# A change to a kernel

A Trainium2 kernel in raw Bass. Each change is traced through the code before it is run; then its result is given, and at the end why.

## The inputs

From the reference program:

~~~python
kernel_name = 'mk_macaron_d2_jaxref_r4_a55e92'
~~~

The reference program's inputs, by name, type and shape:

~~~text
L0_attn_x: float32 [8, 1024, 256]
L0_attn_W_qkv: float32 [256, 768]
L0_attn_W_o: float32 [256, 256]
L0_ffn_W_r: float32 [256, 256]
L0_ffn_W_k: float32 [256, 256]
L0_ffn_W_v: float32 [256, 256]
L0_ffn_mu_r: float32 [256]
L0_ffn_mu_k: float32 [256]
L1_attn_Wq: float32 [256, 256]
L1_attn_Wk: float32 [256, 256]
L1_attn_Wv: float32 [256, 256]
L1_attn_Wo: float32 [256, 256]
L1_ffn_W: float32 [256, 256]
L1_ffn_Wp: float32 [64, 256]
L1_ffn_bp: float32 [64]
L1_ffn_sim: float32 [64, 4]
L1_ffn_temp: float32 [1]
L1_ffn_Wd0: float32 [1, 256]
L1_ffn_Wu0: float32 [256, 1]
L1_ffn_Wd1: float32 [2, 256]
L1_ffn_Wu1: float32 [256, 2]
L1_ffn_Wd2: float32 [4, 256]
L1_ffn_Wu2: float32 [256, 4]
L1_ffn_Wd3: float32 [8, 256]
L1_ffn_Wu3: float32 [256, 8]
~~~

## The kernel

This version passes the check below. Parts that the changes do not touch are left out, as marked.

~~~python
import math
from contextlib import ExitStack
import numpy as np
import concourse.bass as bass
from concourse import mybir
F32 = mybir.dt.float32
F32R = mybir.dt.float32r
I32 = mybir.dt.int32
BF16 = mybir.dt.bfloat16
ALU = mybir.AluOpType
ACT = mybir.ActivationFunctionType
AX = mybir.AxisListType.X
P = 128
B, T, D = 8, 1024, 256
NB = B
H, DK = 16, 16
NT = T // P
KT = D // P
NP2 = NT // 2
CH = 512
NC = T // CH
G = 4
NG = H // G
HP = 32
PROJ = 64
RANKS = (1, 2, 4, 8)
NR = sum(RANKS)
NE = len(RANKS)
# ... lines 29 to 37 left out
def rope_table():
    inv = (1.0 / np.float32(10000.0) ** (np.arange(0, DK, 2, dtype=np.float32) / np.float32(DK))).astype(np.float32)
    freqs = np.outer(np.arange(T, dtype=np.float32), inv).astype(np.float32)
    emb = np.concatenate([freqs, freqs], -1)
    cos, sin = np.cos(emb), np.sin(emb)
    return np.stack([cos[:, 0::2].T, cos[:, 1::2].T, -sin[:, 0::2].T, sin[:, 1::2].T], axis=1).astype(np.float32)
def macaron(nc, a, out):
    ctx = ExitStack()
    with ctx:
        def sb(name, shape, dt=F32):
            return ctx.enter_context(nc.sbuf_tensor(name, shape, dt))
        def sem(name):
            return ctx.enter_context(nc.semaphore(name))
# ... lines 51 to 57 stand in the diff
        mu = sb("mu", [P, 2, 2, KT])
        bpb = sb("bpb", [P, PROJ])
        bsb = sb("bsb", [P, NE])
        first = sb("first", [P, NE])
        ident = sb("ident", [P, P])
        identb = sb("identb", [P, P], BF16)
# ... lines 64 to 70 stand in the diff
        vpad = sb("vpad", [P, NT, H, HP])
        stq = [sb(f"stq{i}", [P, G, T], F32R)[:] for i in range(2)]
        stk = [sb(f"stk{i}", [P, G, T], F32R)[:] for i in range(2)]
        stats = sb("stats", [P, NT, 6])
        mv = sb("mv", [P, NT, 2])
        varep = sb("varep", [P, NT])
        rstd = sb("rstd", [P, NT])
        ntmp = sb("ntmp", [P, 2 * H])
        small = sb("small", [P, 16, NT * NE])
        mhalf = sb("mhalf", [P, NE])
        mxa = sb("mxa", [P, 2, G * NT])
        mxb = sb("mxb", [P, 2, G * NT // 2])
# ... lines 83 to 85 left out
        with nc.sbuf_tensor("arena", [P, 74 * KB], F32) as arena:
            pass
        sb("under_third", [P, 32 * KB])
        third = [sb(n, [P, G, T], F32R)[:] for n in ("stq2", "stk2")]
        sb("over_third", [P, 10 * KB])
        def ar(at, *shape):
            n = math.prod(shape)
            v = arena[:, at * KB:at * KB + n]
            names = "abcd"[:len(shape)]
            return v.rearrange(f"p ({' '.join(names)}) -> p {' '.join(names)}", **dict(zip(names[1:], shape[1:]))) if len(shape) > 1 else v
        xm = [ar(0, KT, T), ar(8, KT, T)]
        kact = ar(16, KT, T)
        th = ar(24, NT, D)
        prod = ar(32, 2, 2, D)
        xns = [ar(at, NT, D) for at in (64, 64, 40, 64, 64, 32)]
# ... lines 101 to 111 stand in the diff
        pexp = ar(8, NPX, 2, CH)
        rhi = ar(32, 2, 2, CH)
        rlo = ar(40, 2, 2, CH)
        ra = ar(48, 2, 2, CH)
        rb = ar(56, 2, 2, CH)
        ytok = ar(64, NT, D)
        stq.append(third[0])
        stk.append(third[1])
        yT1 = ar(8, KT, T)
        ypv = ar(0, 2, CH)
        yrec = ar(4, NC, G, G)
        projb = ar(0, NT, PROJ)
# ... lines 124 to 130 left out
        rsim = ar(22, 16, NE)
        rbp = ar(23, P)
        kmean = ar(24, KT, H)
        ones = ar(25, P)
        bank = [ctx.enter_context(nc.psum_tensor(f"bank{i}", [P, 2 * CH], F32)) for i in range(4)]
        def ps(i, n=1):
            return bank[i // 2][:, (i % 2) * CH:(i % 2) * CH + n * CH]
        mm = nc.tensor.matmul
        w_in, w_mem, w_pool, w_norm = sem("w_in"), sem("w_mem"), sem("w_pool"), sem("w_norm")
        w_tr, w_cp, w_dve, w_act, w_ps2 = sem("w_tr"), sem("w_cp"), sem("w_dve"), sem("w_act"), sem("w_ps2")
        rope_d = nc.inline_tensor(rope_table(), name="rope_table").ap()
# ... lines 142 to 148 stand in the diff
                n = 0
                def load(dst, src):
# ... lines 151 to 163 stand in the diff
                    load(rawd[r0:r0 + r], a[f"L1_ffn_Wd{e}"])
                    for j in range(4):
                        load(rawu[:, :, j, r0:r0 + r], a[f"L1_ffn_Wu{e}"].rearrange("(k p) r -> p k r", p=P))
                    r0 += r
                for m, w in enumerate((a["L0_ffn_mu_k"], a["L0_ffn_mu_r"])):
                    load(mu[:, m, 0, :], w.rearrange("(k p) -> p k", p=P))
                load(bpb[:], a["L1_ffn_bp"].partition_broadcast(P))
                load(rsim[0:PROJ, 0], a["L1_ffn_sim"])
                load(rsim[0:PROJ, 1, 0:1], a["L1_ffn_temp"].partition_broadcast(PROJ))
                load(rsim[0:PROJ, 2, 0:1], a["L1_ffn_bp"].rearrange("(p o) -> p o", o=1))
# ... lines 174 to 193 stand in the diff
                select(ident[:], ALU.not_equal, 1.0, 0, [[-1, P]], 1).then_inc(w_pool, 1)
# ... lines 195 to 206 stand in the diff
                nc.gpsimd.tensor_tensor(rsim[0:PROJ, 5], rsim[0:PROJ, 5], mhalf[0:PROJ, 0:NE], ALU.pow).then_inc(w_norm, 1)
# ... lines 208 to 214 stand in the diff
                            src = raw[:, m, o, k * P:(k + 1) * P]
                            last = nc.tensor.transpose(ps(m)[:, k * D + o * P:k * D + (o + 1) * P], src, ident[:])
                    last.then_inc(w_tr, 1)
                for k in range(KT):
                    nc.tensor.transpose(ps(7)[:, k * PROJ:(k + 1) * PROJ], rawp[0:PROJ, k * P:(k + 1) * P],
                                        ident[0:PROJ, 0:PROJ])
                    nc.tensor.transpose(ps(7)[:, 128 + 16 * k:144 + 16 * k], rawd[0:16, k * P:(k + 1) * P],
                                        ident[0:16, 0:16])
                    last = nc.tensor.transpose(ps(7)[:, 160 + k * P:160 + (k + 1) * P],
                                               rawu[:, k].rearrange("p j r -> p (j r)"), ident[:])
# ... lines 225 to 233 left out
                mm(ps(2)[0:PROJ, 0:NE], ones[0:PROJ, 0:PROJ], rsim[0:PROJ, 3], start=True, stop=True).then_inc(w_ps2, 1)
# ... lines 235 to 237 left out
                mm(ps(4)[:, 0:NE], rbp[0:PROJ, :], rsim[0:PROJ, 6], start=True, stop=True).then_inc(w_ps2, 1)
# ... lines 239 to 243 left out
            def _(dve):
                dve.wait_ge(w_in, 16 * NLOAD)
                nc.vector.tensor_scalar(mu[:, :, 1, :], mu[:, :, 0, :], -1.0, 1.0, ALU.mult, ALU.add).then_inc(w_dve, 1)
                nc.vector.tensor_scalar(rsim[0:PROJ, 4, 1:2], rsim[0:PROJ, 1, 0:1], math.log(1.0 / 0.01), None,
                                        ALU.min).then_inc(w_dve, 1)
                nc.vector.tensor_tensor(rsim[0:PROJ, 3], rsim[0:PROJ, 0], rsim[0:PROJ, 0], ALU.mult).then_inc(w_dve, 1)
# ... lines 250 to 261 left out
                nc.vector.tensor_copy(wup[:], ps(7)[:, 160:160 + D])
                dve.wait_ge(w_tr, 9)
                nc.vector.tensor_copy(wo1[:].rearrange("p k c -> p (k c)"), ps(0))
                dve.wait_ge(w_ps2, 1)
                nc.vector.tensor_copy(rsim[0:PROJ, 5], ps(2)[0:PROJ, 0:NE]).then_inc(w_dve, 1)
                dve.wait_ge(w_act, 1)
                dve.wait_ge(w_norm, 2)
                nc.vector.scalar_tensor_tensor(out=rsim[0:PROJ, 7], in0=rsim[0:PROJ, 0], scalar=rsim[0:PROJ, 4, 0:1],
# ... lines 270 to 276 stand in the diff
                nc.vector.tensor_copy(bsb[:], ps(4)[:, 0:NE])
                wk = wqkv[:, :, D:2 * D].rearrange("p k (h d) -> p k h d", h=H)
                for k in range(KT):
                    nc.vector.reduce_sum(kmean[:, k], wk[:, k], AX).then_inc(w_dve, 1)
                dve.wait_ge(w_dve, 9)
                for k in range(KT):
                    nc.vector.scalar_tensor_tensor(out=wk[:, k], in0=kmean[:, k].unsqueeze(2).broadcast_to([P, H, DK]),
                                                   scalar=-1.0 / DK, in1=wk[:, k], op0=ALU.mult, op1=ALU.add)
                for s in (*stq[:2], *stk[:2]):
                    nc.vector.memset(s[MROW:P].bitcast(F32), 0.0).then_inc(w_dve, 1)
                dve.wait_ge(w_dve, 13)
                for s in stk[:2]:
                    nc.vector.memset(s[MROW:MROW + 2].bitcast(F32), 1.0)
# ... lines 290 to 296 stand in the diff
        max_in = [s[f"mrow{i}"] for i in range(NST)]
        halves_out = [s["halves0"], s["halves1"]]
        x_in = [s["x_in0"], s["x_in1"]]
        with nc.Fori(0, NB) as it:
            with nc.Block() as block:
                nsteps = [0]
                def rsqrt(y, v, tmp):
# ... lines 304 to 313 left out
                def ln_dve(n, c):
                    if n:
                        nc.vector.wait_ge(s["x_upd"], NP2 * (n - 1) + 2 * c + 2)
# ... lines 317 to 325 left out
                    nc.vector.tensor_scalar(varep[:, ts], mv[:, ts, 1], EPS, None, ALU.add).then_inc(s["ln_vareps"], 1)
                    nc.vector.wait_ge(s["ln_vareps"], NC * n + c + 1)
                    rsqrt(rstd[:, ts], varep[:, ts], ntmp[:, 0:4])
                    for t in range(4 * c, 4 * c + 4):
                        nc.vector.tensor_scalar(xns[n][:, t], x[:, t], mv[:, t, 0:1], rstd[:, t:t + 1], ALU.subtract,
                                                ALU.mult).then_inc(s["xn_done"], 1)
# ... lines 332 to 339 left out
                def ln_act(n, c):
                    for k in range(KT):
                        nc.scalar.wait_ge(s["xT_ps"], 4 * n + 2 * c + k + 1)
                        nc.scalar.copy(xnT[:, k, PAD + CH * c:PAD + CH * (c + 1)], ps(2 * c + k)).then_inc(s["xT"], 1)
# ... lines 344 to 347 left out
                def ffn_pool(f, n):
                    for c in range(NC):
                        xT_ready(nc.gpsimd, n, c)
                        for k in range(KT):
                            nc.gpsimd.tensor_scalar(xm[1][:, k, c * CH:(c + 1) * CH],
                                                    xnT[:, k, PAD - 1 + c * CH:PAD - 1 + (c + 1) * CH], mu[:, 1, 1, k:k + 1],
                                                    zcol[:], ALU.mult, ALU.add).then_inc(s["mix_r"], 1)
                def ffn_dve(f, n):
                    for c in range(NC):
                        for m in range(2):
                            for k in range(KT):
                                nc.vector.wait_ge(s[("mix_k", "mix_r")[m]], 4 * f + 2 * c + k + 1)
                                nc.vector.scalar_tensor_tensor(out=xm[m][:, k, c * CH:(c + 1) * CH],
                                                               in0=xnT[:, k, PAD + c * CH:PAD + (c + 1) * CH],
                                                               scalar=mu[:, m, 0, k:k + 1], in1=xm[m][:, k, c * CH:(c + 1) * CH],
                                                               op0=ALU.mult, op1=ALU.add).then_inc(s["mix"], 1)
                    for p in range(NP2):
                        nc.vector.wait_ge(s["th_done"], NP2 * f + p + 1)
                        nc.vector.wait_ge(s["o_ps"], NP2 * f + p + 1)
                        nc.vector.scalar_tensor_tensor(out=prod[:, p % 2].rearrange("p t c -> p (t c)"),
                                                       in0=th[:, 2 * p:2 * p + 2].rearrange("p t c -> p (t c)"), scalar=1.0, in1=ps(4 + p),
                                                       op0=ALU.add, op1=ALU.mult).then_inc(s["prod_done"], 1)
                        nc.vector.wait_ge(s["prod_done"], NP2 * f + p + 1)
                        xv = x[:, 2 * p:2 * p + 2]
                        nc.vector.scalar_tensor_tensor(out=xv, in0=prod[:, p % 2], scalar=0.25, in1=xv, op0=ALU.mult,
                                                       op1=ALU.add).then_inc(s["x_upd"], 1)
# ... lines 374 to 398 left out
                def ffn_act(f, n):
                    for c in range(NC):
# ... lines 401 to 405 left out
                        for m in range(KT):
                            nc.scalar.wait_ge(s["kT_ps"], 4 * f + 2 * c + m + 1)
                            nc.scalar.activation(kact[:, m, c * CH:(c + 1) * CH], ps(4 + 2 * c + m), ACT.Relu).then_inc(s["relu_done"], 1)
# ... lines 409 to 412 left out
                        for p in (2 * c, 2 * c + 1):
                            nc.scalar.wait_ge(s["r_ps"], NP2 * f + p + 1)
                            nc.scalar.activation(th[:, 2 * p:2 * p + 2].rearrange("p t c -> p (t c)"), ps(p), ACT.Tanh,
                                                 scale=0.5).then_inc(s["th_done"], 1)
                def lin_pe():
                    for c in range(NC):
                        ln_pe(1, c)
                        xT_ready(nc.tensor, 1, c)
                        for m in range(KT):
                            for k in range(KT):
                                last = mm(ps(4 + 2 * c + m), wqkv[:, k, m * P:(m + 1) * P],
                                          xnT[:, k, PAD + c * CH:PAD + (c + 1) * CH], start=k == 0, stop=k == KT - 1)
# ... lines 425 to 482 stand in the diff
                            ready(2 * p + i)
                            for g in range(kn):
                                last = mm(ps(b0 + p)[:, i * D:(i + 1) * D], yt[:, g, (2 * p + i) * P:(2 * p + i + 1) * P], w[:, g],
                                          start=g == 0, stop=g == kn - 1)
                        last.then_inc(s["oproj_ps"], 1)
                def attn_out_dve(n, ln, b0):
                    for p in range(NP2):
                        nc.vector.wait_ge(s["oproj_ps"], NP2 * n + p + 1)
                        xv = x[:, 2 * p:2 * p + 2]
                        nc.vector.tensor_tensor(xv, xv, ps(b0 + p).rearrange("p (t c) -> p t c", t=2), ALU.add).then_inc(s["x_upd"], 1)
                        if p % 2:
                            ln_dve(ln, p // 2)
                def lin_act():
                    for c in range(NC):
                        ln_act(1, c)
                        for m in range(KT):
                            nc.scalar.wait_ge(s["q_ps"], 2 * c + m + 1)
                            nc.scalar.copy(qT[:, m, c * CH:(c + 1) * CH], ps(4 + 2 * c + m)).then_inc(s["qT_done"], 1)
                    for p in range(NP2):
                        nc.scalar.wait_ge(s["kv_ps"], p + 1)
                        if p >= 2:
# ... lines 504 to 527 stand in the diff
                        nc.vector.reduce_sum(kvar[:, p % 2].rearrange("p t h -> p (t h)"),
                                             ksq[:, p % 2].rearrange("p t (h d) -> p (t h) d", h=H), AX).then_inc(s["kvar_done"], 1)
                        nc.vector.wait_ge(s["kvar_done"], p + 1)
                        v = kvar[:, p % 2].rearrange("p t h -> p (t h)")
# ... lines 532 to 558 stand in the diff
                        if t % 4 == 0:
                            ln_pe(n, t // 4)
                        xT_ready(nc.tensor, n, t // 4)
                        for k in range(KT):
                            last = mm(ps(4 + t // 4)[:, (t % 4) * RS:(t % 4) * RS + RW], xnT[:, k, tok(t)], wroute[:, k],
                                      start=k == 0, stop=k == KT - 1)
                        if t % 4 == 3:
                            last.then_inc(s["rt_ps"], 1)
                    for t in range(NT):
                        for k in range(KT):
                            mm(ps(t // 2)[:, (t % 2) * D:(t % 2 + 1) * D], xnT[:, k, tok(t)], wf1[:, k], start=k == 0 and t % 2 == 0,
# ... lines 570 to 575 left out
                    for t in range(NT):
                        last = mm(ps(t // 2)[:, (t % 2) * D:(t % 2 + 1) * D], dgT[0:NR, t], wup[0:NR], start=False, stop=True,
                                  skip_group_check=True)
                        if t % 2:
                            last.then_inc(s["base_ps"], 1)
                def exp_act(g, n):
# ... lines 582 to 588 left out
                    nc.scalar.copy(dgT[0:NR].rearrange("p q c -> p (q c)"), ps(6, 2)[0:NR, :]).then_inc(s["dgT_done"], 1)
                RSTEPS = 18
                def exp_dve(g, n):
# ... lines 592 to 636 left out
                    for p in range(NP2):
                        nc.vector.wait_ge(s["base_ps"], NP2 * g + p + 1)
                        xv = x[:, 2 * p:2 * p + 2]
                        nc.vector.scalar_tensor_tensor(out=xv, in0=ps(p).rearrange("p (t c) -> p t c", t=2), scalar=0.5, in1=xv,
                                                       op0=ALU.mult, op1=ALU.add).then_inc(s["x_upd"], 1)
# ... lines 642 to 649 left out
                PER = 3
# ... lines 651 to 653 left out
                EARLY = 9
                def spread(g, i):
                    at = PER * i + (EARLY if g == 0 else 0)
# ... lines 657 to 680 left out
                def ring_free(*unit):
                    if ring[unit] >= RB:
                        nc.tensor.wait_ge(s["ring_used"], ring[unit] - RB + 1)
                def ring_filled(*unit):
                    nc.vector.wait_ge(s["ring_full"], ring[unit] + 1)
                def sm_sync():
                    sp = nc.sync
                    sp.wait_ge(s["x_upd"], 4 * NP2)
                    sp.dma_start(ropet[:].rearrange("p a t -> p (a t)"),
                                 rope_d.rearrange("i a t -> i (a t)").unsqueeze(1).broadcast_to([DK // 2, H, 4 * T])).then_inc(s["rope_in"], 16)
                    for u in range(2 * NC):
# ... lines 692 to 694 left out
                        sp.wait_ge(s["rope_hi"], u + 1)
                        sp.dma_start(dst[0].rearrange("o r t -> r o t")[:, :, cs], rhi[:, u % 2]).then_inc(halves_out[u % 2], 16)
                        sp.wait_ge(s["rope_lo"], u + 1)
                        sp.dma_start(dst[1].rearrange("o r t -> r o t")[:, :, cs], rlo[:, u % 2]).then_inc(halves_out[u % 2], 16)
                    for i in range(2):
                        sp.wait_ge(halves_out[i], 16 * 2 * NC)
                    for g in range(NG):
                        b = g % NST
                        if g == NST - 1:
                            sp.wait_ge(s["third_rows"], 3)
                        if g >= NST:
                            max_rows(g - NST)
                            max_rows(g - NST + 1)
                            sp.wait_ge(s["t_ps"], NTU * (g - NST + 1))
                            sp.wait_ge(max_in[b], 32 * (g // NST))
                        sp.dma_start(stq[b][MROW:MROW + 2].bitcast(F32).rearrange("p h t -> p (h t)"), zero_d).then_inc(stack_in[b], 16)
                        def rows(dram, half, n):
                            v = dram.rearrange("s o (i h) t -> (s o i) (h t)", h=H)
                            return v[DK * half:DK * (half + n), G * T * g:G * T * (g + 1)]
                        for st, r, src in ((stq[b], 0, rows(q_d, 0, 2)), (stq[b], 2, rows(q_d, 0, 2)), (stk[b], 0, rows(k_d, 0, 2)),
                                           (stk[b], 2, rows(k_d, 1, 1)), (stk[b], 3, rows(k_d, 0, 1))):
                            n = src.shape[0]
                            sp.dma_start(st[DK * r:DK * r + n].bitcast(F32).rearrange("p h t -> p (h t)"), src).then_inc(stack_in[b], 16)
                    for g in range(NG - NST + 1, NG):
                        max_rows(g)
                def max_rows(g):
                    nc.sync.wait_ge(s["ring_used"], ring["m", g, 0] + 1)
# ... lines 722 to 724 left out
                def sm_pe():
                    for c in range(NC):
                        ln_pe(4, c)
                        xT_ready(nc.tensor, 4, c)
                        for qk, w in enumerate((wq1, wk1)):
                            u = 2 * c + qk
                            if u >= 2:
                                nc.tensor.wait_ge(s["rope_ab"], 3 * (u - 1))
# ... lines 733 to 736 left out
                            last.then_inc(s["qk_ps"], 1)
                    for p in range(NP2):
# ... lines 739 to 741 left out
                        last.then_inc(s["v1_ps"], 1)
                    def score(g, i):
# ... lines 744 to 753 left out
                        last.then_inc(s["ring_full"], 1)
                    def max_transpose(g):
                        nc.tensor.wait_ge(s["mx_comb"], g + 1)
                        ring_free("m", g, 0)
                        nc.tensor.transpose(ring_bank("m", g, 0)[0:G * NT, 0:P], mxa[:, g % 2], ident[:]).then_inc(s["ring_full"], 1)
# ... lines 759 to 770 left out
                    def values(g, i):
# ... lines 772 to 780 left out
                        for j in range(G):
                            last = mm(ps(4)[HP * j:HP * (j + 1), CH - n:CH], vpad[:, kb, G * g + j], pexp[:, (u - 1 + j // 2) % NPX, j % 2, 0:n],
                                      start=kb == 0, stop=kb == 4 * c + 3, tile_position=(0, HP * j))
                        last.then_inc(s["pv_done"], 1)
                    def y_transpose(g, c):
                        yu = NC * g + c
                        nc.tensor.wait_ge(s["ypv_done"], yu + 1)
                        ring_free("y", g, c)
                        for b in range(4):
                            last = nc.tensor.transpose(ring_bank("y", g, c)[:, b * P:(b + 1) * P], ypv[:, yu % 2, b * P:(b + 1) * P], ident[:])
                        last.then_inc(s["ring_full"], 1)
                    for i in range(NSU):
# ... lines 793 to 798 stand in the diff
                    for u in range(NTU * NG + 2):
                        g, i = divmod(u, NTU)
                        if u + 1 < NTU * NG:
                            tscore(*divmod(u + 1, NTU))
                        if g + 1 < NG:
                            for k in spread(g, i)[:2]:
                                score(g + 1, k)
                        if u % 2 and u >= 3:
                            values(*divmod(u - 2, NTU))
                        if g + 1 < NG:
# ... lines 809 to 817 left out
                    nc.tensor.wait_ge(s["exp_done"], NTU * NG)
                    for c in range(NC):
                        nc.tensor.wait_ge(s["ring_used"], ring["y", NG - 1, c] + 1)
# ... lines 821 to 827 left out
                def sm_dve():
                    nc.vector.wait_ge(s["rope_in"], 16)
                    def low_half(u):
                        nc.vector.wait_ge(s["rope_hi"], u + 1)
                        if u >= 2:
                            nc.vector.wait_ge(halves_out[u % 2], 32 * (u // 2))
                        nc.vector.tensor_tensor(rlo[:, u % 2].bitcast(F32R), ra[:, u % 2], rhi[:, u % 2], ALU.subtract).then_inc(s["rope_lo"], 1)
                    for u in range(2 * NC):
                        c = u // 2
                        cs = slice(c * CH, (c + 1) * CH)
                        nc.vector.wait_ge(s["qk_ps"], u + 1)
                        if u >= 2:
                            low_half(u - 2)
                            nc.vector.wait_ge(s["rope_lo"], u - 1)
                        src = ps(4 + 2 * (u % 2), 2).rearrange("p (o c) -> p o c", o=2)
                        nc.vector.tensor_tensor(ra[:, u % 2], src, ropet[:, 0:2, cs], ALU.mult).then_inc(s["rope_ab"], 1)
                        for o in range(2):
                            nc.vector.tensor_tensor(rb[:, u % 2, o], src[:, 1 - o], ropet[:, 2 + o, cs], ALU.mult).then_inc(s["rope_ab"], 1)
                    for u in (2 * NC - 2, 2 * NC - 1):
                        low_half(u)
                    def maxima(g, i):
# ... lines 849 to 851 left out
                        nc.vector.reduce_max(dst, ring_bank("s", g, i)[:, 0:k1 - k0], AX).then_inc(s["ring_used"], 1)
                    def combine(g):
                        nc.vector.wait_ge(s["ring_used"], ring["s", g, NSU - 1] + 1)
                        late = mxa[:, g % 2].rearrange("p (h q) -> p h q", h=G)[:, :, NT // 2:NT]
                        nc.vector.tensor_tensor(late, late, mxb[:, g % 2].rearrange("p (h q) -> p h q", h=G), ALU.max).then_inc(s["mx_comb"], 1)
                    def negate(g):
# ... lines 858 to 861 left out
                        nc.vector.tensor_scalar(mhi[:, g % 2], mt, -1.0, None, ALU.mult).then_inc(s["m_hl"], 1)
                        nc.vector.wait_ge(s["m_hl"], g + 1)
                        nc.vector.scalar_tensor_tensor(out=mlo[:, g % 2], in0=mt, scalar=-1.0,
                                                       in1=mhi[:, g % 2].bitcast(F32), op0=ALU.mult,
                                                       op1=ALU.subtract).then_inc(s["ring_used"], 1)
                    def finish(g, c):
# ... lines 868 to 870 left out
                        nc.vector.reciprocal(yrec[:, yu % 2], yt[:, :, :, DK]).then_inc(s["y_rec"], 1)
                        nc.vector.wait_ge(s["y_rec"], yu + 1)
                        nc.vector.tensor_tensor(ytok[:, 4 * c:4 * c + 4, G * DK * g:G * DK * (g + 1)].rearrange("p b (j d) -> p b j d", j=G),
                                                yt[:, :, :, 0:DK], yrec[:, yu % 2].unsqueeze(3).broadcast_to([P, 4, G, DK]),
                                                ALU.mult).then_inc(s["ring_used"], 1)
# ... lines 876 to 896 left out
                def sums_out(g, c):
                    nc.scalar.wait_ge(s["pv_done"], (NTU * g + (8 if c == 0 else NTU)) // 2)
                    if NC * g + c >= 2:
                        nc.scalar.wait_ge(s["ring_full"], ring["y", g - 1, c] + 1)
                    nc.scalar.copy(ypv[:, c], ps(4)).then_inc(s["ypv_done"], 1)
                def sm_act():
                    for c in range(NC):
                        ln_act(4, c)
                    for u in range(2 * NC):
                        nc.scalar.wait_ge(s["rope_r"], u + 1)
                        if u >= 2:
                            nc.scalar.wait_ge(halves_out[u % 2], 32 * (u // 2))
                        nc.scalar.copy(rhi[:, u % 2].bitcast(F32R), ra[:, u % 2]).then_inc(s["rope_hi"], 1)
                    for p in range(NP2):
                        nc.scalar.wait_ge(s["v1_ps"], p + 1)
                        nc.scalar.copy(vpad[:, 2 * p:2 * p + 2, :, 0:DK],
                                       ps(p).rearrange("p (t h d) -> p t h d", t=2, h=H)).then_inc(s["v1_done"], 1)
                    for g in range(NG):
                        for i, (c, kb, hp) in enumerate(tunits):
# ... lines 916 to 920 left out
                            nc.scalar.activation(pexp[:, u % NPX, :, 0:n], ps(2 * (u % 2), 2).rearrange("p (j c) -> p j c", j=2)[:, :, 0:n],
                                                 ACT.Exp, scale=DK ** -0.5).then_inc(s["exp_done"], 1)
# ... lines 923 to 926 left out
                    for c in range(NC):
                        for k in range(KT):
                            nc.scalar.wait_ge(s["yT1_ps"], 2 * c + k + 1)
                            nc.scalar.copy(yT1[:, k, c * CH:(c + 1) * CH], ps(2 + k)).then_inc(s["yT1_done"], 1)
                def sm_pool():
                    for u in range(2 * NC):
                        c, qk = u // 2, u % 2
                        nc.gpsimd.wait_ge(s["rope_ab"], 3 * (u + 1))
                        nc.gpsimd.tensor_tensor(ra[:, u % 2], ra[:, u % 2], rb[:, u % 2], ALU.add).then_inc(s["rope_r"], 1)
                    nc.gpsimd.wait_ge(s["rope_lo"], 2 * NC)
                    for h in halves_out:
                        nc.gpsimd.wait_ge(h, 16 * 2 * NC)
                    for st in (stq[2], stk[2]):
                        nc.gpsimd.memset(st[MROW:P].bitcast(F32), 0.0).then_inc(s["third_rows"], 1)
                    nc.gpsimd.wait_ge(s["third_rows"], 2)
                    nc.gpsimd.memset(stk[2][MROW:MROW + 2].bitcast(F32), 1.0).then_inc(s["third_rows"], 1)
                    for g in range(NG):
                        for i in DIAG:
# ... lines 945 to 947 left out
                            nc.gpsimd.affine_select(out=v, in_=v, compare_op=ALU.is_ge, fill=0.0, base=0, pattern=[[0, 2], [1, P]],
                                                    channel_multiplier=-1).then_inc(s["causal_done"], 1)
# ... lines 950 to 952 left out
                def _(sp):
                    for c in range(NC):
                        sp.dma_start(x[:, 4 * c:4 * c + 4], chunk(a["L0_attn_x"], c)).then_inc(x_in[c], 16)
                    sm_sync()
                    for c in range(NC):
                        sp.wait_ge(s["x_upd"], 5 * NP2 + 2 * c + 2)
                        sp.dma_start(chunk(out, c), x[:, 4 * c:4 * c + 4]).then_inc(s["x_out"], 16)
                    sp.wait_ge(s["x_out"], 16 * NC)
# ... lines 961 to 1011 left out
~~~

## The check

Each version is built for the chip and then run in the instruction-level simulator with its race detector on. The run must end, and the outputs must be finite and agree with the reference within bounds. A version can fail by a data race, a semaphore race, a deadlock, NaN or inf, wrong values, a read of memory that it has not written, or a refusal by the build. The simulator fills memory that was never written with NaN and refuses most reads of bytes that still belong to an earlier tile. The race detector takes semaphore waits and drains, with what follows from them, as order. Queue order serves between TensorE's matmuls and transposes, except in the row-tile case below; on another engine it does not order a compute instruction's write after an earlier compute instruction's read, whatever the distance. It also counts as data races, when nothing orders them, two engines on one PSUM bank and 32-partition quadrant, reads included; two matmuls from different row tiles of one tiling mode into one bank and quadrant; and two Pool instructions in which different Q7 cores both read or both write the same 16 partitions, the cores being counted from each operand's start partition. A wait on an engine's compute instruction covers its earlier compute instructions. Most reads of SBUF or PSUM bytes last written under another tensor's name are refused, padding included.

## Change 1, to the kernel above

~~~diff
--- before.py
+++ after.py
@@ -51,7 +51,7 @@
         wr0, wk0, wv0, wq1, wk1, wv1, wf1 = (
             sb(n, [P, KT, D]) for n in ("wr0", "wk0", "wv0", "wq1", "wk1", "wv1", "wf1"))
         wqkv = sb("wqkv", [P, KT, 3 * D])
-        wo0 = sb("wo0", [P, NG, D])
+        wo0 = sb("wo0", [P, KT, D])
         wo1 = sb("wo1", [P, KT, D])
         wroute = sb("wroute", [P, KT, RW])
         wup = sb("wup", [P, D])
@@ -64,7 +64,8 @@
         maskneg = sb("maskneg", [P, P], BF16)
         mask01 = sb("mask01", [P, P])
         hmask = sb("hmask", [P, H // KT])
-        smask = sb("smask", [P, H // KT, HP])
+        pmask = sb("pmask", [P, 2])
+        bdmask = sb("bdmask", [P, H // KT, DK])
         zcol = sb("zcol", [P, 1])
         x = sb("x", [P, NT, D])
         xnT = sb("xnT", [P, KT, PAD + T])
@@ -101,11 +102,11 @@
         qT = ar(0, KT, T)
         khT = ar(8, KT, T)
         kh = ar(16, NT, D)
-        qbd = ar(24, 2, H, P)
-        scm = ar(40, G, CH)
+        qbd = ar(24, KT, 2, T)
+        scm = [ar(40, G, CH), ar(64, G, CH)]
         ksq = ar(48, 2, 2, D)
-        ssb = ar(52, 2, NG, P)
-        yT = ar(56, NG, T)
+        ssb = ar(52, 2, KT, P)
+        yT = ar(54, KT, T)
         kvar = ar(72, 2, 2, H)
         krs = ar(73, 2, 2, H)
         ropet = ar(0, 4, T)
@@ -142,7 +143,7 @@
         q_d = nc.dram_tensor("q_halves", (2, 2, P, T), F32).ap()
         k_d = nc.dram_tensor("k_halves", (2, 2, P, T), F32).ap()
         zero_d = nc.inline_tensor(np.zeros((2, G * T), np.float32), name="zero_rows").ap()
-        NLOAD = 8 + 1 + G + 1 + NE * 5 + 2 + 1 + 3
+        NLOAD = 8 + 1 + 1 + 1 + NE * 5 + 2 + 1 + 3
         with nc.allow_non_contiguous_dma(reason="small weights, once"), nc.Block() as block:
             @block.sync
             def _(sp):
@@ -151,13 +152,12 @@
                     nonlocal n
                     sp.dma_start(dst, src).then_inc(w_in, 16)
                     n += 1
-                sp.wait_ge(w_mem, 3)
+                sp.wait_ge(w_mem, 2)
                 for i, w in enumerate((a["L0_ffn_W_r"], a["L0_ffn_W_k"], a["L0_ffn_W_v"], a["L1_attn_Wq"], a["L1_attn_Wk"],
                                        a["L1_attn_Wv"], a["L1_ffn_W"], a["L1_attn_Wo"])):
                     load(raw[:, i], w.rearrange("(k p) c -> p k c", p=P))
                 load(wqkv[:], a["L0_attn_W_qkv"].rearrange("(k p) c -> p k c", p=P))
-                for j in range(G):
-                    load(wo0[HP * j:HP * j + DK], a["L0_attn_W_o"].rearrange("(g j d) o -> j d g o", g=NG, j=G)[j])
+                load(wo0[:], a["L0_attn_W_o"].rearrange("(k p) c -> p k c", p=P))
                 load(rawp[0:PROJ], a["L1_ffn_Wp"])
                 r0 = 0
                 for e, r in enumerate(RANKS):
@@ -174,20 +174,17 @@
                 assert n == NLOAD, n
             @block.gpsimd
             def _(pool):
-                nc.gpsimd.memset(wo0[:], 0.0).then_inc(w_mem, 1)
                 nc.gpsimd.memset(rawu[:], 0.0).then_inc(w_mem, 1)
                 nc.gpsimd.memset(rawd[:], 0.0).then_inc(w_mem, 1)
-                for t, v in ((ident, 0.0), (identb, 0.0), (maskneg, 0.0), (mask01, 1.0), (hmask, 1.0), (smask, 0.0),
-                             (ones, 1.0)):
+                for t, v in ((ident, 0.0), (identb, 0.0), (maskneg, 0.0), (mask01, 1.0), (hmask, 1.0), (ones, 1.0)):
                     nc.gpsimd.memset(t[:], v).then_inc(w_pool, 1)
                 nc.gpsimd.memset(xnT[:, :, 0:PAD], 0.0)
                 nc.gpsimd.memset(zcol[:], 0.0)
-                nc.gpsimd.memset(vpad[:], 1.0)
+                nc.gpsimd.memset(vpad[:], 0.0)
                 nc.gpsimd.memset(mhalf[:], -0.5)
                 for e in range(NE):
                     nc.gpsimd.memset(first[:, e:e + 1], float(NE - e))
-                pool.wait_ge(w_pool, 7)
-                nc.gpsimd.memset(smask[:, :, 0:DK], 1.0).then_inc(w_pool, 1)
+                pool.wait_ge(w_pool, 6)
                 def select(t, op, fill, base, pattern, cm):
                     return nc.gpsimd.affine_select(out=t, in_=t, compare_op=op, fill=fill, base=base,
                                                    pattern=pattern, channel_multiplier=cm)
@@ -195,12 +192,9 @@
                 select(identb[:], ALU.not_equal, 1.0, 0, [[-1, P]], 1).then_inc(w_pool, 1)
                 select(maskneg[:], ALU.is_ge, MASKED, 0, [[-1, P]], 1).then_inc(w_pool, 1)
                 select(mask01[:], ALU.is_ge, 0.0, 0, [[1, P]], -1).then_inc(w_pool, 1)
-                pool.wait_ge(w_pool, 8)
-                for t, pat in ((hmask[:], [[-DK, H // KT]]), (smask[:], [[-DK, H // KT], [0, HP]])):
-                    neg = [[-s, c] for s, c in pat]
-                    select(t, ALU.is_ge, 0.0, 0, pat, 1).then_inc(w_pool, 1)
-                    pool.wait_ge(w_pool, 13 if t is not None and len(pat) == 1 else 15)
-                    select(t, ALU.is_ge, 0.0, DK - 1, neg, -1).then_inc(w_pool, 1)
+                select(hmask[:], ALU.is_ge, 0.0, 0, [[-DK, H // KT]], 1).then_inc(w_pool, 1)
+                pool.wait_ge(w_pool, 11)
+                select(hmask[:], ALU.is_ge, 0.0, DK - 1, [[DK, H // KT]], -1).then_inc(w_pool, 1)
                 pool.wait_ge(w_dve, 4)
                 nc.gpsimd.tensor_scalar(rsim[0:PROJ, 5], rsim[0:PROJ, 5], 1e-24, None, ALU.max).then_inc(w_norm, 1)
                 pool.wait_ge(w_norm, 1)
@@ -208,7 +202,7 @@
             @block.tensor
             def _(pe):
                 pe.wait_ge(w_in, 16 * NLOAD)
-                pe.wait_ge(w_pool, 9)
+                pe.wait_ge(w_pool, 7)
                 for m in range(7):
                     for k in range(KT):
                         for o in range(KT):
@@ -270,7 +264,9 @@
                                                in1=rsim[0:PROJ, 5], op0=ALU.mult, op1=ALU.mult).then_inc(w_dve, 1)
                 dve.wait_ge(w_dve, 5)
                 nc.vector.tensor_copy(rsim[0:PROJ, 6], rsim[0:PROJ, 7]).then_inc(w_dve, 1)
-                dve.wait_ge(w_pool, 7)
+                dve.wait_ge(w_pool, 12)
+                nc.vector.reduce_sum(pmask[:], hmask[:].rearrange("p (i a) -> p a i", a=2), AX)
+                nc.vector.tensor_copy(bdmask[:], hmask[:].unsqueeze(2).broadcast_to([P, H // KT, DK]))
                 nc.vector.tensor_scalar(rbp[0:PROJ, :], ones[0:PROJ, :], rsim[0:PROJ, 2, 0:1], None, ALU.mult).then_inc(w_dve, 1)
                 dve.wait_ge(w_ps2, 2)
                 nc.vector.tensor_copy(wroute[:, :, PROJ + NR:RW], ps(3)[:, 0:16].rearrange("p (k c) -> p k c", k=KT)[:, :, 0:NE])
@@ -290,7 +286,7 @@
         names = ("x_in0 x_in1 x_out ln_stats ln_aggr ln_vareps newton xn_done xT_ps xT mix_k mix_r mix kT_ps relu_done kact_done r_ps th_done o_ps "
                  "prod_done x_upd q_ps qT_done qbd_done kv_ps ksq_done v_done kvar_done kvar_eps kh_done khT_ps khT_done "
                  "sc_ps sc_masked y_ps yT_done st_ps state_done oproj_ps rt_ps rt_step rt_act dgT_ps dgT_done base_ps "
-                 "rope_in qk_ps rope_ab rope_r rope_hi rope_lo halves0 halves1 stack0 stack1 stack2 third_rows v1_ps v1_done ring_full ring_used mx_comb "
+                 "lin_zero sm_one k_done v_scaled sc_copied sc_sel rope_in qk_ps rope_ab rope_r rope_hi rope_lo halves0 halves1 stack0 stack1 stack2 third_rows v1_ps v1_done ring_full ring_used mx_comb "
                  "m_hl mrow0 mrow1 mrow2 t_ps exp_done causal_done pv_done ypv_done y_rec yT1_ps yT1_done").split()
         s = {n: sem(n) for n in names}
         stack_in = [s[f"stack{i}"] for i in range(NST)]
@@ -425,58 +421,69 @@
                             last.then_inc(s["q_ps"], 1)
                     for p in range(NP2):
                         if p >= 2:
-                            nc.tensor.wait_ge(s["kh_done"], p - 1)
-                            nc.tensor.wait_ge(s["v_done"], p - 1)
+                            nc.tensor.wait_ge(s["k_done"], p - 1)
+                            nc.tensor.wait_ge(s["v_scaled"], p - 1)
                         for i in range(2):
                             for k in range(KT):
                                 last = mm(ps(2 * (p % 2) + i), xnT[:, k, tok(2 * p + i)], wqkv[:, k, D:3 * D], start=k == 0,
                                           stop=k == KT - 1)
                         last.then_inc(s["kv_ps"], 1)
                     for t in range(NT):
-                        nc.tensor.wait_ge(s["kh_done"], t // 2 + 1)
+                        nc.tensor.wait_ge(s["k_done"], t // 2 + 1)
                         nc.tensor.wait_ge(s["qT_done"], 2 * (t // 4) + 2)
                         for k in range(KT):
                             last = nc.tensor.transpose(ps(4 + 2 * (t // 4) + k)[:, (t % 4) * P:(t % 4 + 1) * P],
                                                        kh[:, t, k * P:(k + 1) * P], ident[:])
                             if t % 4 == 3:
                                 last.then_inc(s["khT_ps"], 1)
-                    nc.tensor.wait_ge(s["v_done"], NP2)
+                    nc.tensor.wait_ge(s["lin_zero"], 1)
+                    nc.tensor.wait_ge(s["v_scaled"], NP2)
                     def scores(t):
                         nc.tensor.wait_ge(s["khT_done"], 2 * (t // 4) + 2)
-                        for g in range(NG):
-                            u = NG * t + g
-                            nc.tensor.wait_ge(s["qbd_done"], KT * t + g // 2 + 1)
-                            if u >= 2:
-                                nc.tensor.wait_ge(s["sc_masked"], u - 1)
-                            mm(ps(u % 2), khT[:, g // 2, t * P:(t + 1) * P],
-                               qbd[:, t % 2, G * g:G * g + G], start=True, stop=True).then_inc(s["sc_ps"], 1)
+                        nc.tensor.wait_ge(s["qbd_done"], 4 * (t // 4) + 4)
+                        for k in range(KT):
+                            for r in range(G):
+                                if t and k == 0:
+                                    nc.tensor.wait_ge(s[("sc_masked", "sc_copied")[r // 2]], 2 * (t - 1) + r % 2 + 1)
+                                rows = slice(HP * r, HP * (r + 1))
+                                last = mm(ps(r)[:, k * D:(k + 1) * D], khT[rows, k, t * P:(t + 1) * P],
+                                          qbd[rows, k, :, t * P:(t + 1) * P], start=k == 0, stop=k == KT - 1,
+                                          skip_group_check=True)
+                                if k == KT - 1:
+                                    last.then_inc(s["sc_ps"], 1)
                     scores(0)
                     for t in range(NT):
                         if t < NT - 1:
                             if t:
                                 nc.tensor.wait_ge(s["state_done"], t)
-                            for g in range(NG):
-                                last = mm(ps(4)[:, g * P:(g + 1) * P], kh[:, t, (g // 2) * P:(g // 2 + 1) * P],
-                                          vpad[:, t, G * g:G * g + G], start=t == 0 and g == 0, stop=t == NT - 2,
+                            else:
+                                nc.tensor.wait_ge(s["khT_done"], 4)
+                            for k in range(KT):
+                                last = mm(ps(4)[:, k * P:(k + 1) * P], kh[:, t, k * P:(k + 1) * P],
+                                          vpad[:, t, 8 * k:8 * k + 8, 0:DK], start=t == 0 and k == 0, stop=t == NT - 2,
                                           skip_group_check=True)
                             last.then_inc(s["st_ps"], 1)
-                        y = ps(2 + t % 2)
+                            scores(t + 1)
+                        y = ps(5 + t % 2)
                         if t >= 2:
                             nc.tensor.wait_ge(s["yT_done"], t - 1)
-                        for g in range(NG):
-                            if t:
-                                nc.tensor.wait_ge(s["state_done"], t)
-                                mm(y[:, g * P:(g + 1) * P], ssb[:, (t - 1) % 2, g], qT[:, g // 2, t * P:(t + 1) * P], start=True,
+                        if t:
+                            nc.tensor.wait_ge(s["state_done"], t)
+                            for k in range(KT):
+                                mm(y[:, k * P:(k + 1) * P], ssb[:, (t - 1) % 2, k], qT[:, k, t * P:(t + 1) * P], start=k == 0,
                                    stop=False, skip_group_check=True)
-                            nc.tensor.wait_ge(s["sc_masked"], NG * t + g + 1)
-                            for j in range(G):
-                                last = mm(y[HP * j:HP * (j + 1), g * P:(g + 1) * P], vpad[:, t, G * g + j],
-                                          scm[:, g, j * P:(j + 1) * P], start=t == 0, stop=True, skip_group_check=True,
-                                          tile_position=(0, HP * j))
+                        nc.tensor.wait_ge(s["sc_masked"], 2 * t + 2)
+                        nc.tensor.wait_ge(s["sc_sel"], 2 * t + 2)
+                        vrow = vpad[:, t].rearrange("p h c -> p (h c)")
+                        for k in range(KT):
+                            for o in range(2):
+                                for r in range(G):
+                                    at = HP * (8 * k + 2 * r + o) - DK * o
+                                    last = mm(y[HP * r:HP * (r + 1), k * P:(k + 1) * P], vrow[:, at:at + HP],
+                                              scm[t % 2][:, r, (2 * k + o) * P:(2 * k + o + 1) * P], start=t == 0 and k == 0 and o == 0,
+                                              stop=o == 1, skip_group_check=True, tile_position=(0, HP * r))
                         last.then_inc(s["y_ps"], 1)
-                        if t < NT - 1:
-                            scores(t + 1)
-                    attn_out_pe(0, yT, wo0, NG, 4, lambda t: nc.tensor.wait_ge(s["yT_done"], t + 1))
+                    attn_out_pe(0, yT, wo0, KT, 4, lambda t: nc.tensor.wait_ge(s["yT_done"], (t + 1 if t < 2 else NT)))
                 def attn_out_pe(n, yt, w, kn, b0, ready):
                     for p in range(NP2):
                         for i in range(2):
@@ -504,24 +511,40 @@
                             nc.scalar.wait_ge(s["kvar_done"], p - 1)
                         kv = ps(2 * (p % 2), 2).rearrange("p (t c) -> p t c", t=2)
                         nc.scalar.activation(ksq[:, p % 2], kv[:, :, 0:D], ACT.Square).then_inc(s["ksq_done"], 1)
-                        nc.scalar.copy(vpad[:, 2 * p:2 * p + 2, :, 0:DK],
-                                       kv[:, :, D:2 * D].rearrange("p t (h d) -> p t h d", h=H)).then_inc(s["v_done"], 1)
+                        nc.scalar.copy(kh[:, 2 * p:2 * p + 2], kv[:, :, 0:D]).then_inc(s["k_done"], 1)
                     for c in range(NC):
                         for k in range(KT):
                             nc.scalar.wait_ge(s["khT_ps"], 2 * c + k + 1)
                             nc.scalar.copy(khT[:, k, c * CH:(c + 1) * CH], ps(4 + 2 * c + k)).then_inc(s["khT_done"], 1)
+                    def raw_scores(t):
+                        for i in range(2):
+                            nc.scalar.wait_ge(s["sc_ps"], G * t + 3 + i)
+                            if t >= 2:
+                                nc.scalar.wait_ge(s["y_ps"], t - 1)
+                            nc.scalar.copy(scm[t % 2][:, 2 + i], ps(2 + i)).then_inc(s["sc_copied"], 1)
+                    raw_scores(0)
                     for t in range(NT):
+                        if t + 1 < NT:
+                            raw_scores(t + 1)
                         nc.scalar.wait_ge(s["y_ps"], t + 1)
-                        nc.scalar.copy(yT[:, :, t * P:(t + 1) * P], ps(2 + t % 2).rearrange("p (g c) -> p g c", g=NG)).then_inc(s["yT_done"], 1)
+                        nc.scalar.copy(yT[:, :, t * P:(t + 1) * P], ps(5 + t % 2)[:, 0:D].rearrange("p (k c) -> p k c", k=KT)).then_inc(s["yT_done"], 1)
                 def lin_pool():
+                    nc.gpsimd.memset(vpad[:, :, :, DK:DK + 1], 0.0).then_inc(s["lin_zero"], 1)
                     nc.gpsimd.wait_ge(s["x_upd"], NP2)
+                    for c in range(NC):
+                        for k in range(KT):
+                            nc.gpsimd.wait_ge(s["qT_done"], 2 * c + k + 1)
+                            for o in range(2):
+                                nc.gpsimd.tensor_scalar(qbd[:, k, o, c * CH:(c + 1) * CH], qT[:, k, c * CH:(c + 1) * CH],
+                                                        pmask[:, o:o + 1], zcol[:], ALU.mult, ALU.add).then_inc(s["qbd_done"], 1)
                     for t in range(NT):
-                        nc.gpsimd.wait_ge(s["qT_done"], 2 * (t // 4) + 2)
-                        if t >= 2:
-                            nc.gpsimd.wait_ge(s["sc_ps"], NG * (t - 1))
-                        for k in range(KT):
-                            nc.gpsimd.tensor_tensor(qbd[:, t % 2, 8 * k:8 * k + 8], qT[:, k, t * P:(t + 1) * P].unsqueeze(1).broadcast_to([P, 8, P]),
-                                                    hmask[:].unsqueeze(2).broadcast_to([P, 8, P]), ALU.mult).then_inc(s["qbd_done"], 1)
+                        for i in range(2):
+                            nc.gpsimd.wait_ge(s["sc_copied"], 2 * t + i + 1)
+                            v = scm[t % 2][:, 2 + i].rearrange("p (j c) -> p j c", j=G)
+                            nc.gpsimd.affine_select(out=v, in_=v, compare_op=ALU.is_ge, fill=0.0, base=0, pattern=[[0, G], [1, P]],
+                                                    channel_multiplier=-1).then_inc(s["sc_sel"], 1)
+                    nc.gpsimd.wait_ge(s["y_ps"], NT)
+                    nc.gpsimd.memset(vpad[:, :, :, DK:DK + 1], 1.0).then_inc(s["sm_one"], 1)
                 def lin_dve():
                     for p in range(NP2):
                         nc.vector.wait_ge(s["ksq_done"], p + 1)
@@ -532,27 +555,26 @@
                         nc.vector.tensor_scalar(v, v, DK * EPS, None, ALU.add).then_inc(s["kvar_eps"], 1)
                         nc.vector.wait_ge(s["kvar_eps"], p + 1)
                         rsqrt(krs[:, p % 2].rearrange("p t h -> p (t h)"), v, ntmp[:])
-                        nc.vector.wait_ge(s["v_done"], p + 1)
+                        nc.vector.wait_ge(s["k_done"], p + 1)
                         for i in range(2):
                             last = nc.vector.scalar_tensor_tensor(
-                                out=kh[:, 2 * p + i].rearrange("p (h d) -> p h d", h=H),
-                                in0=ps(2 * (p % 2) + i)[:, 0:D].rearrange("p (h d) -> p h d", h=H), scalar=math.sqrt(DK),
+                                out=vpad[:, 2 * p + i, :, 0:DK],
+                                in0=ps(2 * (p % 2) + i)[:, D:2 * D].rearrange("p (h d) -> p h d", h=H), scalar=math.sqrt(DK),
                                 in1=krs[:, p % 2, i].unsqueeze(2).broadcast_to([P, H, DK]), op0=ALU.mult, op1=ALU.mult)
-                        last.then_inc(s["kh_done"], 1)
+                        last.then_inc(s["v_scaled"], 1)
                     for t in range(NT):
-                        for g in range(NG):
-                            nc.vector.wait_ge(s["sc_ps"], NG * t + g + 1)
-                            if t:
-                                nc.vector.wait_ge(s["y_ps"], t)
-                            nc.vector.tensor_tensor(scm[:, g].rearrange("p (j c) -> p j c", j=G),
-                                                    ps((NG * t + g) % 2).rearrange("p (j c) -> p j c", j=G),
-                                                    mask01[:].unsqueeze(1).broadcast_to([P, G, P]), ALU.mult).then_inc(s["sc_masked"], 1)
                         if t < NT - 1:
                             nc.vector.wait_ge(s["st_ps"], t + 1)
-                            nc.vector.tensor_tensor(ssb[:, t % 2].rearrange("p (a b) c -> p a (b c)", a=2),
-                                                    ps(4).rearrange("p (a c) -> p a c", a=2),
-                                                    smask[:].rearrange("p h c -> p (h c)").unsqueeze(1).broadcast_to([P, 2, 2 * P]),
+                            nc.vector.tensor_tensor(ssb[:, t % 2], ps(4)[:, 0:D].rearrange("p (k c) -> p k c", k=KT),
+                                                    bdmask[:].rearrange("p h d -> p (h d)").unsqueeze(1).broadcast_to([P, KT, P]),
                                                     ALU.mult).then_inc(s["state_done"], 1)
+                        for r in range(2):
+                            nc.vector.wait_ge(s["sc_ps"], G * t + r + 1)
+                            if t >= 2:
+                                nc.vector.wait_ge(s["y_ps"], t - 1)
+                            nc.vector.tensor_tensor(scm[t % 2][:, r].rearrange("p (j c) -> p j c", j=G),
+                                                    ps(r).rearrange("p (j c) -> p j c", j=G),
+                                                    mask01[:].unsqueeze(1).broadcast_to([P, G, P]), ALU.mult).then_inc(s["sc_masked"], 1)
                     attn_out_dve(0, 2, 4)
                 def exp_pe(g, n):
                     for t in range(NT):
@@ -793,6 +815,7 @@
                         score(0, i)
                     max_transpose(0)
                     nc.tensor.wait_ge(s["v1_done"], NP2)
+                    nc.tensor.wait_ge(s["sm_one"], 1)
                     for k in range(EARLY):
                         score(1, k)
                     tscore(0, 0)
~~~

### Trace

1. Hunks in order.
   - `wo0` becomes [P,KT,D] with one load.
   - `smask` goes; `pmask` and `bdmask` come.
   - Arena views `qbd`, `scm` (two), `ssb` and `yT` change.
   - `NLOAD`, `w_mem` and `w_pool` counts drop.
   - `vpad` starts at 0.0.
   - `pmask` and `bdmask` are built on VectorE, and new semaphores are named.
   - `lin_pe` gets row-tiled scores into banks 0..3, state in bank 4 and y in banks 5 and 6.
   - `lin_act` copies k raw and half of the scores; `lin_pool` builds `qbd` and masks that half.
   - `lin_dve` scales v and masks the other half; `sm_pe` waits on `sm_one`.

2. Setup counts. `wo0` has one load, matching the changed 1 in `NLOAD`. Two memsets raise `w_mem` to 2, as the wait asks. Six memsets take `w_pool` to 6; the selects give ident 7, identb 8, maskneg 9, mask01 10, hmask 11, and hmask again 12. TensorE waits 7 for `ident`, and VectorE waits 12 before reading `hmask`. Pool waits on `w_dve` only after its twelfth increment, so there is no cycle. Lines 225-243 and 250-261 are left out and could hold other waits on `w_pool`.

3. Masks. `hmask[p,h]` survives where p-16h>=0 and 15-p+16h>=0, so it is 1 on head p//16. `"p (i a) -> p a i"` summed over i gives head parity in `pmask[p,a]`. `bdmask[p,h,d]` repeats `hmask`. Both are written in the setup block, before the loop's block.

4. Arena. One unit is 256 floats. qT 0-8, khT 8-16, kh 16-24, qbd (4096 floats) 24-40, scm[0] 40-48, ksq 48-52, ssb 52-54, yT 54-62, scm[1] 64-72, kvar 72. None overlap each other. Does scm[1] hit `xns[1]` at 64? Yes, but its writers wait on `sc_ps`, behind the ln transposes on TensorE. Does qbd hit `th` and `prod` (24-36)? Pool waits `x_upd` NP2 first, which covers their VectorE reads. `xns[2]` at 40 is written after `oproj_ps`, behind every y matmul reading scm[0]. These close.

5. k and v. ACT does the Square, then copies k to `kh` (`k_done`). VectorE waits `k_done` p+1 before reading the same banks, so the two never share a bank. For p=2, TensorE waits `k_done` 1 and `v_scaled` 1; for p=3, 2 and 2. Moving the per-token per-head norm from k to v keeps both the sum of k⊗v and (q·k)v unchanged. The VectorE operation has one PSUM input, so it is legal.

6. Scores. For row tile r, `khT[rows]` (32 by 128) times `qbd[rows,k,:,...]` (32 by 256) goes to bank r at k*256. k=0 starts and clears the bank's bits; k=1 lands on clear columns and overwrites. Do different row tiles meet in one bank? No: bank r always has row tile r. `sc_ps` climbs 4t+1..4t+4 in r order; the Trainium skill's TensorE page says MATMULs start and end in program order, also across packed tiles. VectorE waits 4t+1 and 4t+2, ACT 4t+3 and 4t+4.
   Reuse at t=1 waits sc_masked 1, 2 and sc_copied 1, 2; at t=7 it waits 13, 14 on each. That matches the reads of bank r at t-1.

7. Is a row tile at partition 96 legal without a `tile_position`? The TensorE page allows 0/32/64/96, with the row taken from the operands' start partition. What the builder infers when the argument is absent is not printed. The column-tiled matmuls name it and these do not, so a small risk remains.

8. scm buffers. Mask(t) and raw_scores(t) write scm[t%2] after `y_ps` t-1, which is the end of y(t-2), the last reader. At t=2 that is y_ps 1; at t=7, 6. Pool selects after sc_copied 2t+i+1 and TensorE waits sc_sel 2t+2. The select keeps c-p>=0, the same as `mask01`.

9. State. Bank 4 takes k blocks at k*128 with one start at t=0, k=0. The first write waits `khT_done` 4, which frees banks 4-7. st(t) waits state_done t, so VectorE's read does not meet the write. ssb[t%2] was last read by y(t-1), issued before st(t), whose `st_ps` VectorE waits on. This closes.

10. y. In `at = HP*(8k+2r+o) - DK*o`, o=0 reads v_h followed by 16 zeros, and o=1 reads the previous slot's upper 16 zeros followed by v_h. Minimum at is 0 (k=r=o=0); the largest end is 32*15-16+32=496, within 512. Column DK is zeroed under `lin_zero`, which TensorE awaits; columns 17-31 stay at the setup zero.
    Output row 32r+16o+d is channel 16(2r+o)+d, agreeing with the inter-chunk term and with `wo0` loaded as `(k p)`.
    At t=0 each quadrant's first matmul (k=0,o=0) starts; o=1 adds, and k=1,o=0 overwrites clear columns. For t>0 the full matmul at k=0 clears all quadrants, and the rest add.

11. Progress at t=0: st(0), then scores(1) needing masked and copied of 0, then y(0). ACT runs raw_scores(1) before the y(0) copy, and scores(1) is already ahead of y(0). A middle trip: raw_scores(4) waits y_ps 3, which is y(2), issued earlier. VectorE's state(t) needs st(t), issued ahead of scores(t+1). At t=7 the state and next scores drop out on all engines. No cycle.

12. Output projection. p=0 writes bank 4 after y(7), which waited state_done 7. p=1 writes bank 5, last holding y(6), and the changed `ready` waits 8. Banks 6 and 7 are covered too.

13. Softmax side. `sm_one` sets column DK to 1 after `y_ps` NT, and TensorE waits for it before the values. `finish` uses only columns 0:DK and DK, so the zeros in 17-31 do no harm. Do the Pool memsets race with writes of 0:DK by VectorE or ACT? The bytes are disjoint. Each part of `qbd` is written once per loop trip.

14. Weighing: no fault follows from the printed lines. The riskiest new access is the double-buffered `scm`, closed by `nc.vector.wait_ge(s["y_ps"], t - 1)` and its ACT twin. What is left over is the builder's treatment of the row tile at 96. A pass is forecast.

Verdict before the run: it passes the check (chance of passing: 70 in 100).

### Result

The version passed the check. It also gave the right result on a Trainium2 chip.

## Why change 1 passed

A near version failed with a data race:

~~~text
RaceCondition: Single-core race (core 0)
WRITE(arena) without proper synchronization with prior op READ(arena) which is DVE instruction #119, but this WRITE is only synchronized with DVE instructions through #118.
Prior Instruction I-1241 : DVE TensorScalarPtr wait:S[o_ps]>=3 out=[dt.float32@arena_set+8192:[[18944, 128], [1, 512]]] in=[dt.float32@arena_set+7168:[[18944, 128], [1, 512]], 1, dt.float32@bank3_set:[[1024, 128], [1, 512]]] op0=AluOpType.add reverse0=False op1=AluOpType.mult reverse1=False apply_transpose=False is_tensor_scalar_addr=False is_scalar_tensor_tensor=True is_tensor_tensor_scan=False negate_second_output=False  update:S[prod_done]++1
[cut]
~~~

From that version to this one:

~~~diff
--- before.py
+++ after.py
@@ -484,5 +484,5 @@
                                               stop=o == 1, skip_group_check=True, tile_position=(0, HP * r))
                         last.then_inc(s["y_ps"], 1)
-                    attn_out_pe(0, yT, wo0, KT, 4, lambda t: nc.tensor.wait_ge(s["yT_done"], (NT if t < 6 else t + 1)))
+                    attn_out_pe(0, yT, wo0, KT, 4, lambda t: nc.tensor.wait_ge(s["yT_done"], (t + 1 if t < 2 else NT)))
                 def attn_out_pe(n, yt, w, kn, b0, ready):
                     for p in range(NP2):
@@ -531,4 +531,5 @@
                 def lin_pool():
                     nc.gpsimd.memset(vpad[:, :, :, DK:DK + 1], 0.0).then_inc(s["lin_zero"], 1)
+                    nc.gpsimd.wait_ge(s["x_upd"], NP2)
                     for c in range(NC):
                         for k in range(KT):
~~~

The easiest break is the arena overlay. `qbd = ar(24, KT, 2, T)` covers units 24 to 40, where `th` (24-32) and `prod` (32-36) lay. In `lin_pool`, `nc.gpsimd.wait_ge(s["x_upd"], NP2)` holds the Pool writes until VectorE's fourth x update, whose wait covers its earlier reads.

The near version lacks that line. I-1241 reads arena+7168, unit 28: `th[:, 4:6]`, p=2, matching `wait:S[o_ps]>=3` and bank3. The message does not print the writer. It is likely the first `qbd` write at k=0, o=1, c=0, which starts at unit 28 and is 512 floats long, the same bytes. `qT_done` alone leads back, through the normalised tokens of chunk 0, to `ln_dve(1, 0)` and its wait for `x_upd` 2. That leaves the p=2 read unordered, likely the gap between #118 and #119.

The other differing line, the `ready` lambda, does not bear on the message. The new form still waits NT=8 before bank 5 is rewritten, where 7 is needed.

The rule, from the check as stated and from the message: a write needs a semaphore path from an earlier read on another engine.

The trace in hindsight. Step 4 decided it: "Pool waits `x_upd` NP2 first, which covers their VectorE reads" is the exact protection the near version lacks. The last step ranked the double-buffered `scm` as riskiest instead; its waits do hold, y_ps 1 at t=2 and 6 at t=7.

Step 10's "the rest add" is loose: for t>0 the k=1 inter-chunk matmul lands on cleared columns and overwrites, and only the later ones add. Recounted: w_pool 12, sc_masked 13 and 14 at t=7, the vpad slice end 496, and bank 5 last holding y(6).

The result settles step 7's doubt: the row tile at partition 96 builds without `tile_position`. It also settles step 2's caveat: the left-out setup lines hold no wait that hangs.

To carry over. When a rewritten producer fills an arena view that overlays an earlier phase's buffers, compute the overlap and check that the writing engine's waits lead back to the last reader there. A wait on the new data may lead back only to the first chunk of the old phase.
